# One routed tile fewer, earlier slot placement, the last hidden transpose placed inside a down product, and a fifth output tile prepared ahead in the recurrent stage

A Trainium2 kernel in raw Bass, reviewed for correctness before it was run.

## The reference

~~~python
import numpy as np
import jax
import jax.numpy as jnp
def _softmax(x, axis=-1):
    return jax.nn.softmax(x, axis=axis)
def _gelu(x):
    return jax.nn.gelu(x, approximate=True)
def _silu(x):
    return jax.nn.silu(x)
def _sigmoid(x):
    return jax.nn.sigmoid(x)
def _layernorm(x, axis=-1, eps=1e-05):
    m = jnp.mean(x, axis=axis, keepdims=True)
    v = jnp.var(x, axis=axis, keepdims=True)
    return (x - m) / jnp.sqrt(v + eps)
def _scatter_add(tgt, idx, src, axis=0):
    return tgt.at[idx].add(src)
def _segment_sum(src, seg, n):
    return jax.ops.segment_sum(src, seg, n)
kernel_name = 'mk_adaln_ffn_d2_seqx_r2_535917'
def setup_inputs(seed: int=0):
    np.random.seed(seed)
    _w = jnp.asarray
    def _rec_inputs():
        import jax
        import jax.numpy as jnp
        _rk = jax.random.key(seed)
        x = -0.0002928 + 1 * jax.random.normal(jax.random.fold_in(_rk, 1), (32, 128, 512), jnp.float32)
        _lenS = 128 - jax.random.randint(jax.random.fold_in(_rk, 7), (32,), 0, max(1, 128 // 4) + 1, jnp.int32)
        _lenS2 = 128 - jax.random.randint(jax.random.fold_in(_rk, 8), (32,), 0, max(1, 128 // 4) + 1, jnp.int32)
        cond_1024 = 0.000887014 + 1.03683 * jax.random.normal(jax.random.fold_in(_rk, 11), (32, 512), jnp.float32)
        itok_BxS_2_50255 = jax.random.randint(jax.random.fold_in(_rk, 12), (32, 128), 2, 25128, jnp.int32)
        return (x, cond_1024, itok_BxS_2_50255)
    x, cond_1024, itok_BxS_2_50255 = _rec_inputs()
    def _L0_cond_setup():
        import jax, jax.numpy as jnp
        import numpy as np
        TOP_K = 2
        N_EXPERTS = 8
        N_SHARED = 1
        EPS = 1e-09
        key = jax.random.key(seed)
        ks = jax.random.split(key, 10)
        B, T, d = (2, 1024, 512)
        h_s, h_r, E = (1024, 256, N_EXPERTS)
        return {'x': jax.random.normal(ks[0], (B, T, d), jnp.float32), 't_emb': jax.random.normal(ks[1], (B, d), jnp.float32), 'router_w': jax.random.normal(ks[2], (E, d), jnp.float32) * 0.01, 'router_t_w': jax.random.normal(ks[3], (E, d), jnp.float32) * 0.01, 'router_bias': jnp.zeros((E,), jnp.float32), 'sw1': jax.random.normal(ks[4], (h_s, d), jnp.float32) * 0.02, 'sw3': jax.random.normal(ks[5], (h_s, d), jnp.float32) * 0.02, 'sw2': jax.random.normal(ks[6], (d, h_s), jnp.float32) * 0.02, 'rw1': jax.random.normal(ks[7], (E, h_r, d), jnp.float32) * 0.02, 'rw2': jax.random.normal(ks[8], (E, d, h_r), jnp.float32) * 0.02}
    _L0_cond_all = _L0_cond_setup()
    _L0_cond_in = {k: v for k, v in _L0_cond_all.items() if k in ('router_w', 'router_t_w', 'router_bias', 'sw1', 'sw3', 'sw2', 'rw1', 'rw2')}
    del _L0_cond_all
    def _L0_ffn_setup():
        import jax, jax.numpy as jnp
        import numpy as np
        B, S, H = (8, 2048, 512)
        NAV = 128
        E = 8
        F = 2 * H
        key = jax.random.key(seed)
        ks = jax.random.split(key, 12)
        def w(k, shape, fan_in):
            return jax.random.normal(k, shape, dtype=jnp.float32) / np.sqrt(fan_in)
        return {'hidden_states': jax.random.normal(ks[0], (B, S, H), dtype=jnp.float32), 'Wp1': w(ks[1], (H, NAV), H), 'bp1': jnp.zeros((NAV,), jnp.float32), 'Wp2': w(ks[2], (NAV, E), NAV), 'bp2': jnp.zeros((E,), jnp.float32), 'W1': w(ks[3], (E, H, F), H), 'b1': jnp.zeros((E, F), jnp.float32), 'W2': w(ks[4], (E, F, H), F), 'b2': jnp.zeros((E, H), jnp.float32), 'Wo': w(ks[5], (H, H), H), 'bo': jnp.zeros((H,), jnp.float32)}
    _L0_ffn_all = _L0_ffn_setup()
    _L0_ffn_in = {k: v for k, v in _L0_ffn_all.items() if k in ('Wp1', 'bp1', 'Wp2', 'bp2', 'W1', 'b1', 'W2', 'b2', 'Wo', 'bo')}
    del _L0_ffn_all
    def _L1_cond_setup():
        import jax, jax.numpy as jnp
        import numpy as np
        HASH_PRIME = 5099
        MIN_CAPACITY = 4
        key = jax.random.key(seed)
        ks = jax.random.split(key, 8)
        B, T, D, F, E = (8, 1024, 512, 1024, 16)
        return {'x': jax.random.normal(ks[0], (B, T, D), dtype=jnp.float32), 'token_ids': jax.random.randint(ks[1], (B, T), 0, 50257, dtype=jnp.int32), 'shift_state': jax.random.normal(ks[2], (B, D), dtype=jnp.float32), 'time_maa_k': jax.random.uniform(ks[3], (D,), dtype=jnp.float32), 'time_maa_r': jax.random.uniform(ks[4], (D,), dtype=jnp.float32), 'w_recept': jax.random.normal(ks[5], (D, D), dtype=jnp.float32) * 0.02, 'w_key': jax.random.normal(ks[6], (E, D, F), dtype=jnp.float32) * 0.02, 'w_value': jax.random.normal(ks[7], (E, F, D), dtype=jnp.float32) * 0.02}
    _L1_cond_all = _L1_cond_setup()
    _L1_cond_in = {k: v for k, v in _L1_cond_all.items() if k in ('time_maa_k', 'time_maa_r', 'w_recept', 'w_key', 'w_value')}
    del _L1_cond_all
    def _L1_ffn_setup():
        import jax, jax.numpy as jnp
        import numpy as np
        from jax import lax
        T, B, I, M, O = (128, 64, 512, 512, 512)
        def _xavier(key, shape):
            fan_out, fan_in = shape
            limit = float(np.sqrt(6.0 / (fan_in + fan_out)))
            return jax.random.uniform(key, shape, jnp.float32, -limit, limit)
        key = jax.random.key(seed)
        ks = jax.random.split(key, 9)
        x = jax.random.normal(ks[0], (T, B, I), jnp.float32)
        return {'x': x, 'wf': _xavier(ks[1], (M, I)), 'uf': _xavier(ks[2], (M, M)), 'bf': jnp.zeros((M,), jnp.float32), 'wi': _xavier(ks[3], (M, I)), 'ui': _xavier(ks[4], (M, M)), 'bi': jnp.zeros((M,), jnp.float32), 'wc': _xavier(ks[5], (M, I)), 'uc': _xavier(ks[6], (M, M)), 'bc': jnp.zeros((M,), jnp.float32), 'wo': _xavier(ks[7], (O, I)), 'uo': _xavier(ks[8], (O, M)), 'bo': jnp.zeros((O,), jnp.float32), 'in_c': jnp.zeros((M,), jnp.float32)}
    _L1_ffn_all = _L1_ffn_setup()
    _L1_ffn_in = {k: v for k, v in _L1_ffn_all.items() if k in ('wf', 'uf', 'bf', 'wi', 'ui', 'bi', 'wc', 'uc', 'bc', 'wo', 'uo', 'bo', 'in_c')}
    del _L1_ffn_all
    return {'x': x, 'cond_1024': cond_1024, 'itok_BxS_2_50255': itok_BxS_2_50255, 'L0_cond_router_w': _L0_cond_in['router_w'], 'L0_cond_router_t_w': _L0_cond_in['router_t_w'], 'L0_cond_router_bias': _L0_cond_in['router_bias'], 'L0_cond_sw1': _L0_cond_in['sw1'], 'L0_cond_sw3': _L0_cond_in['sw3'], 'L0_cond_sw2': _L0_cond_in['sw2'], 'L0_cond_rw1': _L0_cond_in['rw1'], 'L0_cond_rw2': _L0_cond_in['rw2'], 'L0_ffn_Wp1': _L0_ffn_in['Wp1'], 'L0_ffn_bp1': _L0_ffn_in['bp1'], 'L0_ffn_Wp2': _L0_ffn_in['Wp2'], 'L0_ffn_bp2': _L0_ffn_in['bp2'], 'L0_ffn_W1': _L0_ffn_in['W1'], 'L0_ffn_b1': _L0_ffn_in['b1'], 'L0_ffn_W2': _L0_ffn_in['W2'], 'L0_ffn_b2': _L0_ffn_in['b2'], 'L0_ffn_Wo': _L0_ffn_in['Wo'], 'L0_ffn_bo': _L0_ffn_in['bo'], 'L1_cond_time_maa_k': _L1_cond_in['time_maa_k'], 'L1_cond_time_maa_r': _L1_cond_in['time_maa_r'], 'L1_cond_w_recept': _L1_cond_in['w_recept'], 'L1_cond_w_key': _L1_cond_in['w_key'], 'L1_cond_w_value': _L1_cond_in['w_value'], 'L1_ffn_wf': _L1_ffn_in['wf'], 'L1_ffn_uf': _L1_ffn_in['uf'], 'L1_ffn_bf': _L1_ffn_in['bf'], 'L1_ffn_wi': _L1_ffn_in['wi'], 'L1_ffn_ui': _L1_ffn_in['ui'], 'L1_ffn_bi': _L1_ffn_in['bi'], 'L1_ffn_wc': _L1_ffn_in['wc'], 'L1_ffn_uc': _L1_ffn_in['uc'], 'L1_ffn_bc': _L1_ffn_in['bc'], 'L1_ffn_wo': _L1_ffn_in['wo'], 'L1_ffn_uo': _L1_ffn_in['uo'], 'L1_ffn_bo': _L1_ffn_in['bo'], 'L1_ffn_in_c': _L1_ffn_in['in_c']}
def reference(x, cond_1024, itok_BxS_2_50255, L0_cond_router_w, L0_cond_router_t_w, L0_cond_router_bias, L0_cond_sw1, L0_cond_sw3, L0_cond_sw2, L0_cond_rw1, L0_cond_rw2, L0_ffn_Wp1, L0_ffn_bp1, L0_ffn_Wp2, L0_ffn_bp2, L0_ffn_W1, L0_ffn_b1, L0_ffn_W2, L0_ffn_b2, L0_ffn_Wo, L0_ffn_bo, L1_cond_time_maa_k, L1_cond_time_maa_r, L1_cond_w_recept, L1_cond_w_key, L1_cond_w_value, L1_ffn_wf, L1_ffn_uf, L1_ffn_bf, L1_ffn_wi, L1_ffn_ui, L1_ffn_bi, L1_ffn_wc, L1_ffn_uc, L1_ffn_bc, L1_ffn_wo, L1_ffn_uo, L1_ffn_bo, L1_ffn_in_c):
    import jax
    import jax.numpy as jnp
    def _L0_cond_ref(x, t_emb, router_w, router_t_w, router_bias, sw1, sw3, sw2, rw1, rw2):
        import jax, jax.numpy as jnp
        import numpy as np
        TOP_K = 2
        N_EXPERTS = 8
        N_SHARED = 1
        EPS = 1e-09
        B, T, C = x.shape
        N = B * T
        x_flat = x.reshape(N, C)
        shared_out = jnp.einsum('nh,dh->nd', jax.nn.silu(x_flat @ sw1.T) * (x_flat @ sw3.T), sw2)
        t_bias = t_emb @ router_t_w.T
        t_bias_flat = jnp.broadcast_to(t_bias[:, None, :], (B, T, N_EXPERTS)).reshape(N, N_EXPERTS)
        s = jax.nn.sigmoid((x_flat @ router_w.T + t_bias_flat).astype(jnp.float32))
        sel_scores = s + router_bias
        _, topk_idx = jax.lax.top_k(sel_scores, TOP_K)
        s_sel = jnp.take_along_axis(s, topk_idx, axis=1)
        denom = jnp.sum(s_sel, axis=1, keepdims=True)
        gates = jnp.where(denom > EPS, s_sel / (denom + EPS), 1.0 / TOP_K).astype(x.dtype)
        combine = jnp.sum(gates[:, :, None] * jax.nn.one_hot(topk_idx, N_EXPERTS, dtype=x.dtype), axis=1)
        H = jax.nn.gelu(jnp.einsum('nd,ehd->enh', x_flat, rw1), approximate=False)
        O = jnp.einsum('enh,edh->end', H, rw2)
        routed_out = jnp.einsum('end,ne->nd', O, combine)
        out = (shared_out + routed_out) / (N_SHARED + TOP_K)
        return out.reshape(B, T, C)
    def _L0_ffn_ref(hidden_states, Wp1, bp1, Wp2, bp2, W1, b1, W2, b2, Wo, bo):
        import jax, jax.numpy as jnp
        import numpy as np
        B, S, H = (8, 2048, 512)
        NAV = 128
        E = 8
        F = 2 * H
        last = hidden_states[:, -1, :]
        logits = jax.nn.gelu(last @ Wp1 + bp1, approximate=False) @ Wp2 + bp2
        action_probs = jax.nn.softmax(logits, axis=-1)
        sel = jnp.argmax(action_probs, axis=-1)
        w1 = W1[sel]
        w2 = W2[sel]
        h = jax.nn.gelu(jnp.einsum('bsh,bhf->bsf', hidden_states, w1) + b1[sel][:, None, :], approximate=False)
        reasoned = jnp.einsum('bsf,bfh->bsh', h, w2) + b2[sel][:, None, :]
        out = reasoned @ Wo + bo
        return hidden_states + 0.3 * out
    def _L1_cond_ref(x, token_ids, shift_state, time_maa_k, time_maa_r, w_recept, w_key, w_value):
        import jax, jax.numpy as jnp
        import numpy as np
        HASH_PRIME = 5099
        MIN_CAPACITY = 4
        B, T, D = x.shape
        E = w_key.shape[0]
        N = B * T
        C = max(MIN_CAPACITY, N // E)
        xprev = jnp.concatenate([shift_state[:, None, :], x[:, :-1]], axis=1)
        dxprev = xprev - x
        xk = x + dxprev * time_maa_k
        xr = x + dxprev * time_maa_r
        e_idx = token_ids.reshape(N).astype(jnp.int32) * HASH_PRIME % E
        onehot = (e_idx[:, None] == jnp.arange(E, dtype=jnp.int32)[None, :]).astype(jnp.int32)
        pos = jnp.take_along_axis(jnp.cumsum(onehot, axis=0), e_idx[:, None], axis=1)[:, 0] - 1
        keep = pos < C
        slot = jnp.where(keep, e_idx * C + pos, E * C)
        xk_flat = xk.reshape(N, D)
        buf = jnp.zeros((E * C + 1, D), dtype=x.dtype).at[slot].set(xk_flat)
        expert_in = buf[:E * C].reshape(E, C, D)
        h = jnp.square(jax.nn.relu(jnp.einsum('ecd,edf->ecf', expert_in, w_key)))
        expert_out = jnp.einsum('ecf,efd->ecd', h, w_value)
        out_pad = jnp.concatenate([expert_out.reshape(E * C, D), jnp.zeros((1, D), dtype=x.dtype)], axis=0)
        y = out_pad[slot].reshape(B, T, D)
        r = jax.nn.sigmoid(jnp.einsum('btd,ed->bte', xr, w_recept))
        return r * y
    def _L1_ffn_ref(x, wf, uf, bf, wi, ui, bi, wc, uc, bc, wo, uo, bo, in_c):
        import jax, jax.numpy as jnp
        import numpy as np
        from jax import lax
        T, B, I, M, O = (128, 64, 512, 512, 512)
        def _xavier(key, shape):
            fan_out, fan_in = shape
            limit = float(np.sqrt(6.0 / (fan_in + fan_out)))
            return jax.random.uniform(key, shape, jnp.float32, -limit, limit)
        batch = x.shape[1]
        c0 = jnp.broadcast_to(in_c, (batch, in_c.shape[0]))
        def step(c, xt):
            ft = jax.nn.sigmoid(xt @ wf.T + c @ uf.T + bf)
            it = jax.nn.sigmoid(xt @ wi.T + c @ ui.T + bi)
            gt = jnp.tanh(xt @ wc.T + c @ uc.T + bc)
            c = ft * c + it * gt
            return (c, None)
        c_final, _ = lax.scan(step, c0, x)
        h = jnp.tanh(jnp.einsum('tbi,oi->tbo', x, wo) + c_final @ uo.T + bo)
        return h
    x = x + _L0_ffn_ref(_L0_cond_ref(x, cond_1024, L0_cond_router_w, L0_cond_router_t_w, L0_cond_router_bias, L0_cond_sw1, L0_cond_sw3, L0_cond_sw2, L0_cond_rw1, L0_cond_rw2), L0_ffn_Wp1, L0_ffn_bp1, L0_ffn_Wp2, L0_ffn_bp2, L0_ffn_W1, L0_ffn_b1, L0_ffn_W2, L0_ffn_b2, L0_ffn_Wo, L0_ffn_bo)
    x = x + _L1_ffn_ref(_L1_cond_ref(x, itok_BxS_2_50255, cond_1024, L1_cond_time_maa_k, L1_cond_time_maa_r, L1_cond_w_recept, L1_cond_w_key, L1_cond_w_value), L1_ffn_wf, L1_ffn_uf, L1_ffn_bf, L1_ffn_wi, L1_ffn_ui, L1_ffn_bi, L1_ffn_wc, L1_ffn_uc, L1_ffn_bc, L1_ffn_wo, L1_ffn_uo, L1_ffn_bo, L1_ffn_in_c)
    return x
_drawn_inputs = setup_inputs
def setup_inputs(seed=0):
    import zlib
    import numpy as np
    out = dict(_drawn_inputs(seed))
    spreads = {'L0_cond_router_bias': (0.0, 0.434),
     'L0_ffn_bp1': (0.0, 0.1),
     'L0_ffn_bp2': (0.0, 0.1),
     'L0_ffn_b1': (0.0, 0.568),
     'L0_ffn_b2': (0.0, 0.268),
     'L0_ffn_bo': (0.0, 0.27),
     'L1_ffn_bf': (0.0, 0.1),
     'L1_ffn_bi': (0.0, 0.302),
     'L1_ffn_bc': (0.0, 0.1),
     'L1_ffn_bo': (0.0, 0.1),
     'L1_ffn_in_c': (0.0, 0.305)}
    factors = {'cond_1024': 3.667,
     'L0_cond_router_w': 5.308,
     'L0_cond_router_t_w': 3.873,
     'L0_ffn_Wp1': 3.877,
     'L0_ffn_W1': 8.0,
     'L0_ffn_W2': 3.856,
     'L1_cond_time_maa_r': 8.0,
     'L1_cond_w_recept': 4.668,
     'L1_ffn_wf': 8.0,
     'L1_ffn_wi': 8.0}
    for name, (base, spread) in spreads.items():
        noise = np.random.default_rng([zlib.crc32(name.encode()), seed]).standard_normal(out[name].shape)
        drawn = base * np.exp(spread * noise) if base else spread * noise
        out[name] = jnp.asarray(drawn.astype(out[name].dtype))
    for name, factor in factors.items():
        out[name] = (out[name] * factor).astype(out[name].dtype)
    return out
~~~

## The kernel before

This version passed the check below.

Parts that the change does not touch are left out, as marked.

~~~python
import concourse.bass as bass
from concourse import mybir
from contextlib import ExitStack
FP32 = mybir.dt.float32
FP32R = mybir.dt.float32r
BF16 = mybir.dt.bfloat16
I32 = mybir.dt.int32
U32 = mybir.dt.uint32
ALU = mybir.AluOpType
ACT = mybir.ActivationFunctionType
AX = mybir.AxisListType.X
P = 128
NB = 32
NTOK = NB * P
D = 512
DC = D // P
HS = 1024
HC = HS // P
HR = 256
RC = HR // P
ER = 8
EH = 16
CAP = NTOK // EH
RT = 2 * NTOK // P + ER
NSLOT = RT * P
SLOT1, SLOT2, SLOTH, GATE1, GATE2, TOKEN = range(6)
REC = 6
EARLY = 5
ROUTED_BYTES = ER * 4 * HS * 4
AHEAD_BYTES = 4 * D * 4
UNITS = 6
STATE_BYTES = (2 * D + 2 * UNITS * HS + 2 * D + D) * 4
EPS = 1e-9
DVE_BIG = 3.0e38
NW = 3
CHECKED = (40, 48, 56, 64, RT)
CHOICE_BYTES = DC * D * 4
FIRST_BYTES = (D + 16) * 4
HALF_BYTES = NW * DC * 2 * HS * 4
# ... lines 40 to 43 left out
def wait_apart(eng, sem, n):
    if isinstance(n, int) and n <= 0:
        return
    eng.wait_ge(sem, n)
    eng.nop(nofuse=True)
def software_pipeline(eng, tiles, stages, unroll=1):
    depth = max(lag for lag, _ in stages)
    head = -(-(depth + unroll) // unroll) * unroll
    def step(j, par, block=None):
        for lag, stage in stages:
            i = j - lag
            n = (par - lag) % unroll
            if not isinstance(i, int):
                stage(*((i, n, block + (par - lag - n) // unroll) if unroll > 1 else (i,)))
            elif 0 <= i < tiles:
# ... lines 59 to 64 left out
    for j in range(tiles, tiles + depth):
        step(j, j % unroll)
def straight(tiles, stages):
    for j in range(tiles + max(lag for lag, _ in stages)):
        for lag, stage in stages:
            if 0 <= j - lag < tiles:
                stage(j - lag)
def product(pe, out, a, w, first, last):
    (a_hi, a_lo), (w_hi, w_lo) = a, w
    pe.matmul(out, a_hi, w_hi, start=first, stop=False, skip_group_check=True)
    pe.matmul(out, a_hi, w_lo, start=False, stop=False, skip_group_check=True)
    return pe.matmul(out, a_lo, w_hi, start=False, stop=last, skip_group_check=True)
def sems(nc, ctx, prefix, names):
    own = {n[1:]: nc.alloc_semaphore(prefix + n[1:]) for n in names.split() if n[0] == "~"}
    names = " ".join(n for n in names.split() if n[0] != "~")
    made = {n: ctx.enter_context(nc.semaphore(prefix + n)) for n in names.split()}
# ... lines 81 to 90 left out
def stage_shared(nc, ins, d, keep):
    G = 8
    TG = NB // G
    NU = 12
    d["w"] = nc.dram_tensor("mid_w", [2 * ER + 2, P, DC, 2, HS], FP32, kind="Internal").ap()
    raw_experts = ins["rw"].rearrange("e p (l n) -> p e l n", l=2)
    keep["table"] = nc.alloc_sbuf_tensor("table", [1, 4, NB], I32, side="right")
    keep["rec"] = nc.alloc_sbuf_tensor("first_rec", [P, REC], I32, side="right")
    keep["unused_by"] = nc.alloc_sbuf_tensor("unused_by", [1, 2, len(CHECKED)], I32, side="right")
# ... lines 100 to 111 left out
    with ExitStack() as ctx:
        right = lambda n, s, t=FP32: ctx.enter_context(nc.sbuf_tensor("s1_" + n, s, t, side="right"))
        sb = lambda n, s, t=FP32: ctx.enter_context(nc.sbuf_tensor("s1_" + n, s, t))
        ps = lambda n, s, t=FP32: ctx.enter_context(nc.psum_tensor("s1_" + n, s, t))
        S = sems(nc, ctx, "s1_", "const ~hash_const ~late_const ~x_in0 ~x_in1 logits_t logits_sum logits bias_ps bias "
# ... lines 117 to 167 left out
        NPAIR = 2 * TG
# ... lines 169 to 185 left out
        COLUMNS = ((0, 0), (0, 1), (1, 0), (1, 1))
# ... lines 187 to 202 left out
        PARTS = [(w, k) for w in ("w1", "w2") for k in range(DC)]
        NPART = len(PARTS)
        POINTS = HC + TG
# ... lines 206 to 256 left out
        def _(pool):
# ... lines 258 to 262 left out
            for dst, src, name in ((ids[:], ins["ids"], "hash_const"),
# ... lines 264 to 266 left out
                pool.dma_start(dst, src).then_inc(S[name], 16)
            pool.dma_start(d["hash_out"][NTOK:NTOK + 1, :], zero[0:1, :]).then_inc(S["zero_out"], 16)
            for i in range(NB):
                pool.wait_ge(S["gu"], 3 + i * (HC - 3) // NB)
# ... lines 271 to 280 left out
        def _(act):
# ... lines 282 to 338 left out
            def routed_hi(e):
                act.wait_ge(S["gu"], G * HC)
                act.wait_ge(S[f"rw_in{e}"], 16)
                act.activation(keep["w"][:, e, :, 0], keep["w_raw"][e][:, :, 1], ACT.Copy).then_inc(S["rw_hi"], 1)
            def o_out(g):
                for m in range(TG):
                    if g == G - 1:
# ... lines 346 to 348 left out
                    act.wait_ge(S["mm2"], g * TG + m + 1)
                    wait_for(act, S[f"o_out{m % 2}"], (g * (TG // 2) + m // 2) * 16)
                    if g == 0 and m == 0:
                        act.wait_ge(S["logits"], G)
# ... lines 353 to 355 left out
                    act.wait_ge(S["o_ready"], g * TG + m + 1)
                    act.dma_start(d["shared"][g * TG + m], o_sb[:, m % 2]).then_inc(S[f"o_out{m % 2}"], 16)
            for k in range(DC):
                split_first(k)
# ... lines 360 to 367 left out
        def _(dve):
# ... lines 369 to 450 left out
            gate = [col[:, 4], col[:, 5]]
            def choose(c):
                one = (oh1[:, 0:ER], oh2)[c]
                if c == 0:
# ... lines 455 to 480 left out
            def slots():
# ... lines 482 to 503 left out
                for c, one in ((0, oh1[:, 0:ER]), (1, oh2)):
                    op(dve.tensor_tensor(t2[:, 0:ER], slot, one, ALU.mult))
                    op(dve.tensor_reduce(col[:, c], t2[:, 0:ER].rearrange("p e i -> p i e"), AX, ALU.add))
                    (op, lambda x: signal(x, "rec_done"))[c](dve.tensor_copy(rec[:, :, SLOT1 + c], col[:, c]))
            def places():
                for c in range(2):
                    op(dve.tensor_scalar(hid, rec[:, :, SLOT1 + c], 7, None, ALU.arith_shift_right))
                    op(dve.tensor_copy(place[:, c, 0], hid))
                    op(dve.tensor_scalar(hid, rec[:, :, SLOT1 + c], P - 1, None, ALU.bitwise_and))
                    op(dve.tensor_copy(place[:, c, 1], hid))
                op(dve.tensor_tensor(tile_ge, tile_no[:], end[:, None, :].to_broadcast([P, RT, ER]), ALU.is_ge))
                op(dve.tensor_reduce(tile_e[:], tile_ge, AX, ALU.add))
                op(dve.tensor_scalar(keep["route"][0:1, 1], tile_e[0:1], float(ER - 1), None, ALU.min))
# ... lines 517 to 583 left out
            add_bias(6)
            add_bias(7)
            hidden(0, 5)
            choose(0)
            hidden(0, 6)
            choose(1)
            hidden(0, 7)
            hidden(0, 8)
            gates()
            slots()
            x_lo(1)
            for point in range(HC, POINTS):
                if is_part(0, point):
                    part_lo(part_at(0, point))
            places()
            for g in range(1, G):
                for c in range(HC + 1):
                    hidden(g, c)
                    if c > 0 and is_part(g, c - 1):
                        part_lo(part_at(g, c - 1))
                    if g == 1 and c > TG:
                        one_hots(c - TG - 1)
                    elif g == 2:
                        if c == 1:
                            add_list(0)
                        if c == 6:
                            add_list(1)
# ... lines 611 to 620 left out
                if g + 1 < G:
                    x_lo(g + 1)
                for point in range(HC, POINTS):
                    if is_part(g, point):
                        part_lo(part_at(g, point))
            add_list(G - 1)
            dve.wait_ge(S["list_sum"], G)
# ... lines 628 to 634 left out
        def _(pe):
# ... lines 636 to 684 left out
            def list_tokens(l, g):
# ... lines 686 to 688 left out
                for n in range(NPAIR):
                    mm = pe.matmul(aux_ps[:, 0:2 * RT], in_tile[:, n], tile_of[:, n].rearrange("p v t -> p (v t)"),
                                   start=(n == 0), stop=(n == NPAIR - 1))
                mm.then_inc(S["list_ps"], 1)
            def rank():
# ... lines 694 to 696 left out
                pe.matmul(ranks_ps[:, 256:512], same_part[:], flat8, start=True, stop=True, skip_group_check=True)
                pe.matmul(others_ps, other_part[:], flat8, start=True, stop=True).then_inc(S["pe_rank"], 1)
            def down(g, lists=0):
                first = isinstance(g, int) and g == 0
                if first:
# ... lines 702 to 725 left out
            pe.wait_ge(S["hash_members"], 1)
            pe.matmul(aux_ps[:, :], ones[:], flat, start=True, stop=True).then_inc(S["pe_rank"], 1)
            score_t(1)
            turn_scores(0)
            pe.wait_ge(S["hash_total_read"], 1)
            pe.matmul(aux_ps[:, :], tri[:], flat, start=True, stop=True).then_inc(S["pe_rank"], 1)
            for c in range(2, 5):
                gate_up(0, c, c + 1)
# ... lines 734 to 759 left out
def stage_routed(nc, ins, d, keep):
    with ExitStack() as ctx:
        sb = lambda n, s, t=FP32: ctx.enter_context(nc.sbuf_tensor("s2_" + n, s, t))
        ps = lambda n, s, t=FP32: ctx.enter_context(nc.psum_tensor("s2_" + n, s, t))
        S = sems(nc, ctx, "s2_", "w_in5 w_in6 w_in7 w_hi w_lo wo_in0 wo_in1 wo_hi wo_lo tx x_hi x_lo mm1 "
# ... lines 765 to 768 left out
        E = keep["early"]
# ... lines 770 to 775 left out
        ctx.enter_context(nc.sbuf_tensor("s2_loaded_ahead", [P, (ROUTED_BYTES + AHEAD_BYTES) // 4], FP32, side="right"))
        right = lambda n, s, t=FP32: ctx.enter_context(nc.sbuf_tensor("s2_" + n, s, t, side="right"))
        NI = 4
# ... lines 779 to 786 left out
        WO_AT = (5, 10)
        CHOICE = 2
# ... lines 789 to 791 left out
        LATE = [(e, layer) for e in range(EARLY, ER) for layer in range(2)]
        LATE_AT = 2
# ... lines 794 to 826 left out
        def _(sp):
            for e in range(EARLY, ER):
                sp.dma_start(w_raw[e][:, :, 1], raw_experts[:, e]).then_inc(S[f"w_in{e}"], 16)
            for n in range(2):
                sp.wait_ge(E[f"o_out{n}"], 16 * NB // 2)
            sp.dma_start(wo_raw[:], ins["square"][0]).then_inc(S["wo_in0"], 16)
            for dst, src in ((wp1[:], ins["wp1"]), (wp2[:], ins["wp2"]), (bp1[:], ins["bp1"]),
# ... lines 834 to 836 left out
            def store(i):
                sp.wait_ge(S["o_ready"], i + 1)
                sp.dma_start(d["routed"][i * P:(i + 1) * P], o_sb[:, i % NI]).then_inc(S[f"o_out{i % NI}"], 16)
            def load(i):
                if i == WO_AT[0] + DC - 1:
# ... lines 842 to 877 left out
        def _(pool):
            for i in range(NI, RT):
# ... lines 880 to 883 left out
                if i == ER + 2 * NI + 2 + CHOICE:
                    pool.wait_ge(S["rec_in"], 16)
                    pool.wait_ge(S["wo_lo"], 2 * DC)
                    for n in range(NI):
                        pool.wait_ge(S[f"o_out{n}"], 16 * ER // NI)
                    for n, slot in enumerate((SLOT1, SLOT2)):
                        pool.indirect_dma_start(routed[n], None, d["routed"][0:ER * P],
# ... lines 891 to 893 left out
        def _(act):
# ... lines 895 to 906 left out
            def o_copy(i):
                act.wait_ge(S["mm2"], i + 1)
                wait_for(act, S[f"o_out{i % NI}"], i // NI * 16)
                act.activation(o_sb[:, i % NI], o_ps[i % 2][:], ACT.Copy).then_inc(S["o_ready"], 1)
            def late_hi(i):
# ... lines 912 to 916 left out
            def wo_hi(i):
                if i in wo_piece:
# ... lines 919 to 921 left out
                    act.activation(keep["wo_hi"][:, m, k], quarter(wo_raw)[:, k], ACT.Copy).then_inc(S["wo_hi"], 1)
            def choose(i):
                i -= CHOICE
                if i == CHECKED[0] + 4:
# ... lines 926 to 935 left out
        def _(dve):
# ... lines 937 to 1018 left out
            def next_runs():
                op(dve.tensor_reduce(later, pairs, AX, ALU.max))
                signal(dve.tensor_tensor(table[0:1, 2], later, order[:, 2], ALU.mult), "ordered")
            def choose(i):
                i -= CHOICE
                if i == 18:
# ... lines 1025 to 1044 left out
                if i == 33:
                    next_runs()
            straight(RT, [(1, x_lo_), (2, h_lo), (0, late_lo), (3, wo_lo), (0, choose)])
        @block.tensor
        def _(pe):
            now = {}
            CHOSEN = {20: "turned_read", 22: "nav_gelu", 24: "logits_read", 28: "key_read"}
            def find_weights(i):
                now[i] = i if i < ER else pe.value_load(slots[0:1, i:i + 1], min_val=0, max_val=ER - 1)
            def weights(i, layer, part, c):
                return w[:, bass.ds(now[i], 1), layer, part, c].rearrange("p o n -> p (o n)")
            def turn_x(i):
                pe.wait_ge(E[f"tile_in{i % NI}"], i // NI * 16 + 16)
                wait_for(pe, S["x_lo"], i - 1)
                for k in range(DC):
                    mm = pe.transpose(tx_ps[i % 2][:, k], x[:, i % NI, k * P:(k + 1) * P], ident[:])
                mm.then_inc(S["tx"], 1)
            def up(i):
                pe.wait_ge(S["x_lo"], i + 1)
                if EARLY <= i < ER:
# ... lines 1065 to 1067 left out
                    c = slice(k * HR, (k + 1) * HR)
                    mm = product(pe, h_ps[i % 2][:], (x_hi[:, i % 2, k], x_lo[:, i % 2, k]),
                                 (weights(i, 0, 0, c), weights(i, 0, 1, c)), k == 0, k == DC - 1)
                mm.then_inc(S["mm1"], 1)
            def turn_h(i):
                pe.wait_ge(S["gelu"], i + 1)
                wait_for(pe, S["h_lo"], i - 1)
                if i + 2 - CHOICE in CHOSEN:
                    pe.wait_ge(S[CHOSEN[i + 2 - CHOICE]], 1)
                for k in range(RC):
                    mm = pe.transpose(th_ps[i % 2][:, k], h[:, i % 2, k * P:(k + 1) * P], ident[:])
                mm.then_inc(S["th"], 1)
            def down(i):
                pe.wait_ge(S["h_lo"], i + 1)
                if EARLY <= i < ER:
                    pe.wait_ge(S["w_lo"], 2 * (i - EARLY) + 2)
                wait_for(pe, S["o_ready"], i - 1)
                for k in range(RC):
                    c = slice(k * D, (k + 1) * D)
                    mm = product(pe, o_ps[i % 2][:], (ht_hi[:, i % 2, k], ht_lo[:, i % 2, k]),
                                 (weights(i, 1, 0, c), weights(i, 1, 1, c)), k == 0, k == RC - 1)
                mm.then_inc(S["mm2"], 1)
                if i + 2 < RT:
                    find_weights(i + 2)
            def choose(i):
                i -= CHOICE
                if i == 19:
                    pe.wait_ge(S["y_ready"], 1)
                    for k in range(DC):
                        mm = pe.transpose(turned_ps[:, k], y[:, k * P:(k + 1) * P], ident[0:NB, 0:NB])
                    mm.then_inc(S["turned"], 1)
                if i == 21:
                    pe.wait_ge(S["turned_read"], 1)
                    for k in range(DC):
                        mm = pe.matmul(nav_ps, wp1[:, k], y_t[:, k], start=(k == 0), stop=(k == DC - 1),
                                       skip_group_check=True)
                    mm.then_inc(S["nav"], 1)
                if i == 23:
                    pe.wait_ge(S["nav_gelu"], 1)
                    pe.matmul(logit_ps, nav[:], wp2[:], start=True, stop=True, skip_group_check=True
                              ).then_inc(S["logits"], 1)
                if i == 27:
                    pe.wait_ge(S["key"], 1)
                    pe.transpose(key_ps, c[:, 5:6], ident[0:NB, 0:NB]).then_inc(S["key_turned"], 1)
            for i in range(2):
                find_weights(i)
            straight(RT, [(2, up), (3, down), (2, turn_h), (0, turn_x), (0, choose)])
def stage_choose(nc, ins, d, keep):
    return
def stage_ffn(nc, ins, d, keep):
    with ExitStack() as ctx:
        sb = lambda n, s, t=FP32: ctx.enter_context(nc.sbuf_tensor("s4_" + n, s, t))
        ps = lambda n, s, t=FP32: ctx.enter_context(nc.psum_tensor("s4_" + n, s, t))
        S = sems(nc, ctx, "s4_", "rec_in1 hrec_in0 hrec_in1 ~routed1_in ~routed2_in b1_in b2_in "
                 "w1_in0 w1_in1 w2_in00 w2_in01 w2_in10 w2_in11 "
                 "part_y y base x_plus_y ty y_hi y_lo half_y half_ty half_y_hi half_y_lo h_ps h_add gelu th h_hi "
                 "h_lo mm2 z_add tz z_hi z_lo mmo x1 x1_out prev_in dx k_part xk r_part xr ~xk_sent txr xr_hi "
                 "xr_lo mmr r_ready ~r_out hashed_in hashed_hi shift shifted ~first_hash0 ~first_hash1")
        R = keep["routed"]
        S = S | {n: R["s4_" + n] for n in ("rec_in0", "shared_in", "x_in", "params_in", "first_w10", "first_w11", "first_w20", "first_w21")}
# ... lines 1128 to 1133 left out
        right = lambda n, s, t=FP32: ctx.enter_context(nc.sbuf_tensor("s4_" + n, s, t, side="right"))
# ... lines 1135 to 1180 left out
        is_last = lambda i: isinstance(i, int) and i == NB - 1
        block = ctx.enter_context(nc.Block(no_gpsimd_drain=True))
        def batch(eng, i):
            return eng.value_load(order[0:1, 1, bass.ds(i, 1)], min_val=0, max_val=NB - 1)
# ... lines 1185 to 1243 left out
                    for m in range(2):
                        sp.dma_start(keep["s5_x"][:, m], d["hash_in"][m * P:(m + 1) * P]).then_inc(S[f"first_hash{m}"], 16)
                sp.wait_ge(S["r_ready"], i + 1)
                sp.dma_start(d["r"][b], r[:]).then_inc(S["r_out"], 16)
            software_pipeline(sp, NB, [(0, load_rec), (2, load_b2), (1, load_b1), (3, store_x1),
                                       (0, load_shared), (0, load_x), (5, store_r)], 2)
            sp.wait_ge(S["x1_out"], 16 * NB)
        @block.gpsimd
        def _(pool):
            def gather(i, n, turn):
                if isinstance(i, int) and i == 0:
                    for m in range(4):
                        pool.wait_ge(R[f"o_out{m}"], 16 * RT // 4)
                pool.wait_ge(S[f"rec_in{n}"], turn * 16 + 16)
                for k, slot in enumerate((SLOT1, SLOT2)):
                    wait_apart(pool, S[("part_y", "y")[k]], i)
                    pool.indirect_dma_start(routed[k][:], None, d["routed"],
                                            bass.IndirectOffsetOnAxis(rec[:, n, slot:slot + 1].bitcast(U32), 0)
                                            ).then_inc(S[f"routed{k + 1}_in"], 16)
            def add_base(i, n, turn):
                pool.wait_ge(S["x_in"], i * 16 + 16)
                pool.wait_ge(S["y"], i + 1)
                wait_for(pool, S["base"], i)
                pool.tensor_tensor(base_part[:], x[:], y[:], ALU.add).then_inc(S["x_plus_y"], 1)
                pool.wait_ge(S["x_plus_y"], i + 1)
                wait_for(pool, S["x1"], i - 1)
                pool.tensor_tensor(base[:, n], base_part[:], bo[:], ALU.add).then_inc(S["base"], 1)
            def mix(i, n, turn):
                if not (isinstance(i, int) and i == NB - 1):
                    pool.wait_ge(S["prev_in"], i * 48 + 48)
                    pool.tensor_tensor(dx[:], prev[:], x1[:], ALU.subtract).then_inc(S["dx"], 1)
# ... lines 1275 to 1286 left out
                pool.indirect_dma_start(d["hash_in"], bass.IndirectOffsetOnAxis(hrec[:, n, SLOTH:SLOTH + 1].bitcast(U32), 0),
                                        xk[:], None, bounds_check=NTOK - 1, oob_is_err=False).then_inc(S["xk_sent"], 16)
            software_pipeline(pool, NB, [(0, gather), (1, add_base), (3, mix)], 2)
        @block.scalar
# ... lines 1291 to 1474 left out
        def _(pe):
# ... lines 1476 to 1478 left out
            def find_weights(i, n, turn):
                now["up"], now["down"] = slot(pe, 0, i), slot(pe, 1, i)
            def up(m):
                def stage(i, n, turn):
                    if m == 0:
# ... lines 1484 to 1499 left out
                return stage
            def turn_h(m):
                def stage(i, n, turn):
                    pe.wait_ge(S["gelu"], 2 * i + m + 1)
# ... lines 1504 to 1518 left out
            def turn_y(i, n, pair):
# ... lines 1520 to 1526 left out
                turn(y, "y", ty_ps, "y_lo", 0, "ty")(i, n, pair)
            def down(i, n, turn):
                wait_for(pe, S["z_add"], i)
                for k in range(HC):
# ... lines 1531 to 1563 left out
            def shift_last(i, n, turn):
                if is_last(i):
# ... lines 1566 to 1569 left out
                    pe.matmul(z_ps[:], shift[:], x1[:], start=True, stop=False)
                    pe.matmul(z_ps[:], ident[0:1, :], prev[0:1, :], start=False, stop=True).then_inc(S["shifted"], 1)
            software_pipeline(pe, NB, [
                (1, find_weights), (1, up(0)), (2, turn(z, "z_add", tz_ps, "xr_lo", 1, "tz")), (1, up(1)), (1, turn_h(0)),
# ... lines 1574 to 1576 left out
def stage_hashed(nc, ins, d, keep):
    with ExitStack() as ctx:
        sb = lambda n, s, t=FP32: ctx.enter_context(nc.sbuf_tensor("s5_" + n, s, t))
        ps = lambda n, s, t=FP32: ctx.enter_context(nc.psum_tensor("s5_" + n, s, t))
        S = sems(nc, ctx, "s5_", "w1_in w2_in w1_hi w1_lo w2_hi w2_lo tx0 tx1 x_hi0 x_hi1 x_lo0 x_lo1 "
# ... lines 1582 to 1585 left out
        F = keep["ffn"]
        S = S | {f"x_in{m}": F[f"first_hash{m}"] for m in range(2)}
# ... lines 1588 to 1595 left out
        right = lambda n, s, t=FP32: ctx.enter_context(nc.sbuf_tensor("s5_" + n, s, t, side="right"))
        GP = 3 * DC * D // EH
# ... lines 1598 to 1610 left out
        NST = 4
        staged = right("staged", [P, NST, HS])
        w2_lo = sb("w2_lo", [P, DC, HS], FP32R)
        NQ = 4
# ... lines 1615 to 1627 left out
        def _(sp):
# ... lines 1629 to 1642 left out
            def store(m):
                def stage(e):
                    sp.wait_ge(S[f"o_ready{m}"], e + 1)
                    sp.dma_start(d["hash_out"][bass.ds(e * CAP + m * P, P)], o_sb[m][:]).then_inc(S[f"o_out{m}"], 16)
                return stage
            def load_ahead(e):
# ... lines 1649 to 1671 left out
        def _(act):
# ... lines 1673 to 1703 left out
            def out(m):
                def stage(e):
                    act.wait_ge(S["mm2"], 2 * e + m + 1)
                    wait_for(act, S[f"o_out{m}"], e * 16)
                    act.activation(o_sb[m][:], o_ps[m][:], ACT.Copy).then_inc(S[f"o_ready{m}"], 1)
                return stage
# ... lines 1710 to 1786 left out
        def _(pe):
            def turn_x(m):
                def stage(e):
                    pe.wait_ge(S[f"x_in{m}"], e * 16 + 16)
# ... lines 1791 to 1794 left out
                return stage
            def up(q):
                def stage(e):
                    if q == 0:
# ... lines 1799 to 1808 left out
                return stage
            def down(m):
                def stage(e):
                    wait_for(pe, S[f"o_ready{m}"], e)
# ... lines 1813 to 1830 left out
def stage_recurrent(nc, ins, d, keep, out):
    with ExitStack() as ctx:
        sb = lambda n, s, t=FP32: ctx.enter_context(nc.sbuf_tensor("s6_" + n, s, t))
        ps = lambda n, s, t=FP32: ctx.enter_context(nc.psum_tensor("s6_" + n, s, t))
        S = sems(nc, ctx, "s6_", "params_in wo_in wo_hi wo_lo rec_in ~y_in r_in r_sig x2 tx x_raw x_hi x_lo xpart "
                 "gates added acted ig fc c tc c_hi c_lo late_in uo_in ct_ready const_ps const "
                 "p_hi p_lo p_ps p_add p_tanh x1_in0 x1_in1 x1_in2 x1_in3 p_out out0 out1 out2 out3")
        H = keep["hashed"]
        ctx.enter_context(nc.sbuf_tensor("s6_loaded_ahead", [P, STATE_BYTES // 4], FP32, side="right"))
        NG = 3
        G_G, G_I, G_F = range(NG)
# ... lines 1842 to 1862 left out
        NO = 4
        EARLY_P = 3
        c_x1 = [bias[:, 0], bias[:, 1], bias[:, 2], gate[:, 0]]
        p_out = [r[:], y[:], gate[:, 1], c[:]]
        p_sum = [x2[:], gate[:, 2]]
        p_ps = [g_ps[n % 2][n // 2][:] for n in range(NO)]
        block = ctx.enter_context(nc.Block(no_gpsimd_drain=True))
        @block.sync
        def _(sp):
# ... lines 1872 to 1886 left out
            def load_x1(i, n, turn):
                wait_for(sp, S["p_out"], i - NO + 1)
                sp.dma_start(c_x1[n], d["x1"][i]).then_inc(S[f"x1_in{n}"], 16)
            def store(i, n, turn):
                sp.wait_ge(S["p_out"], i + 1)
                sp.dma_start(out[i], p_out[n]).then_inc(S[f"out{n}"], 16)
            sp.wait_ge(S["c"], NB)
            software_pipeline(sp, NB, [(0, load_x1), (3, store)], NO)
            for n in range(NO):
                sp.wait_ge(S[f"out{n}"], 16 * NB // NO)
        @block.gpsimd
        def _(pool):
# ... lines 1899 to 1908 left out
            for m in range(2):
                pool.wait_ge(H[f"o_out{m}"], 16 * EH)
            fetch(0)
            with pool.Fori(1, NB) as i:
                fetch(i)
        @block.scalar
        def _(act):
            def r_sigmoid(i):
                wait_for(act, S["r_in"], i * 16)
                act.activation(r[:], r[:], ACT.Sigmoid).then_inc(S["r_sig"], 1)
            def x_parts(i, n, turn):
                act.wait_ge(S["tx"], i + 1)
                act.activation(x2t[:, i], tx_ps[:], ACT.Copy).then_inc(S["x_raw"], 1)
                act.wait_ge(S["x_raw"], i + 1)
                wait_apart(act, S["xpart"], (i - 1) * NG)
                act.activation(x_hi[:, n], x2t[:, i], ACT.Copy).then_inc(S["x_hi"], 1)
            def gates(i, n, turn):
                for g, f in ((G_G, ACT.Tanh), (G_I, ACT.Sigmoid), (G_F, ACT.Sigmoid)):
                    act.wait_ge(S["added"], i * NG + g + 1)
                    act.activation(gate[:, g], gate[:, g], f).then_inc(S["acted"], 1)
            def p_hi(i, n, turn, early=False):
                if isinstance(i, int) and i < NO and not early:
                    return
                wait_apart(act, S["p_ps"], i - 1)
                act.activation(x_hi[:, n], x2t[:, i], ACT.Copy).then_inc(S["p_hi"], 1)
            def before_output(i, n, turn):
                if isinstance(i, int) and i == NB - 1:
                    act.wait_ge(S["wo_in"], 16)
                    act.wait_ge(S["xpart"], NB * NG)
                    act.activation(wo_hi.rearrange("p k n -> p (k n)"), raw[:].rearrange("p u n -> p (u n)"),
                                   ACT.Copy).then_inc(S["wo_hi"], 1)
                    act.wait_ge(S["x_raw"], NB)
                    for t in range(2):
                        p_hi(t, t, 0, early=True)
            def c_part(s):
                if isinstance(s, int) and s == NB:
                    return
                act.wait_ge(S["tc"], s)
                act.activation(c_hi[:], tc_ps[:], ACT.Copy).then_inc(S["c_hi"], 1)
            software_pipeline(act, NB, [
                (0, lambda i, n, turn: r_sigmoid(i)), (2, before_output), (2, gates),
                (2, lambda i, n, turn: c_part(i + 1)), (0, x_parts)], 2)
            p_hi(2, 0, 1, early=True)
            act.wait_ge(S["tc"], NB)
            act.activation(ct[:], tc_ps[:].rearrange("p k n -> p (k n)"), ACT.Copy).then_inc(S["ct_ready"], 1)
            p_hi(3, 1, 1, early=True)
            def p_tanh(i, n, turn):
                act.wait_ge(S["p_add"], i + 1)
                act.activation(p_sum[n], p_sum[n], ACT.Tanh).then_inc(S["p_tanh"], 1)
            software_pipeline(act, NB, [(0, p_hi), (2, p_tanh)], 2)
        @block.vector
        def _(dve):
            def x_lo_(i, n, turn):
                dve.wait_ge(S["x_hi"], i + 1)
                dve.tensor_tensor(x_lo[:, n], x2t[:, i], x_hi[:, n], ALU.subtract).then_inc(S["x_lo"], 1)
            def gates(i, n, turn):
                if isinstance(i, int) and i == 0:
                    dve.wait_ge(S["params_in"], 48)
                for g in (G_G, G_I, G_F):
# ... lines 1968 to 1976 left out
                dve.tensor_tensor(gate[:, G_F], gate[:, G_F], c[:], ALU.mult).then_inc(S["fc"], 1)
                dve.wait_ge(S["ig"], i + 1)
                dve.wait_ge(S["fc"], i + 1)
                wait_for(dve, S["tc"], i)
                dve.tensor_tensor(c[:], gate[:, G_F], gate[:, G_I], ALU.add).then_inc(S["c"], 1)
            def p_lo(i, n, turn, early=False):
                if isinstance(i, int) and i < EARLY_P and not early:
                    return
                n = n % 2
                dve.wait_ge(S["p_hi"], i + 1)
                dve.tensor_tensor(x_lo[:, n], x2t[:, i], x_hi[:, n], ALU.subtract).then_inc(S["p_lo"], 1)
            def p_lo_rest(i, n, turn):
                if not isinstance(i, int) or i > EARLY_P:
                    p_lo(i, n, turn)
            def before_output(i, n, turn):
                if isinstance(i, int) and i == NB - 1:
                    dve.wait_ge(S["wo_hi"], 1)
                    dve.tensor_tensor(wo_lo.rearrange("p k n -> p (k n)"), raw[:].rearrange("p u n -> p (u n)"),
                                      wo_hi.rearrange("p k n -> p (k n)"), ALU.subtract).then_inc(S["wo_lo"], 1)
                    for t in range(2):
                        p_lo(t, t, 0, early=True)
            def c_part(s):
                if isinstance(s, int) and s == NB:
                    return
                dve.wait_ge(S["c_hi"], s)
                dve.tensor_tensor(c_lo[:], tc_ps[:], c_hi[:], ALU.subtract).then_inc(S["c_lo"], 1)
            software_pipeline(dve, NB, [(2, before_output), (2, gates), (2, lambda i, n, turn: c_part(i + 1)), (0, x_lo_)], 2)
            p_lo(2, 2, 0, early=True)
            p_lo(3, 3, 0)
            dve.wait_ge(S["late_in"], 16)
            dve.wait_ge(S["const_ps"], 1)
            dve.tensor_tensor(bo[:], g_ps[0][2][:], bo[:], ALU.add).then_inc(S["const"], 1)
            dve.wait_ge(S["const"], 1)
            def p_add(i, n, turn):
                dve.wait_ge(S["p_ps"], i + 1)
                wait_for(dve, S["p_out"], i - 1)
                dve.tensor_tensor(p_sum[n % 2], p_ps[n], bo[:], ALU.add).then_inc(S["p_add"], 1)
            def p_out_(i, n, turn):
                dve.wait_ge(S["p_tanh"], i + 1)
                dve.wait_ge(S[f"x1_in{n}"], turn * 16 + 16)
                wait_for(dve, S[f"out{n}"], turn * 16)
                dve.tensor_tensor(p_out[n], p_sum[n % 2], c_x1[n], ALU.add).then_inc(S["p_out"], 1)
            software_pipeline(dve, NB, [(2, p_add), (0, p_lo_rest), (3, p_out_)], NO)
        @block.tensor
        def _(pe):
            def turn_x(i, n, turn):
                pe.wait_ge(S["x2"], i + 1)
                wait_for(pe, S["x_raw"], i)
# ... lines 2025 to 2027 left out
            def x_part(gs):
                def stage(i, n, turn):
                    pe.wait_ge(S["x_lo"], i + 1)
                    for g in gs:
                        wait_for(pe, S["added"], (i - 2) * NG + g + 1)
                        for k in range(DC):
                            at_zero = isinstance(i, int) and i == 0
                            mm = product(pe, g_ps[n][g][:], (x_hi[:, n, k], x_lo[:, n, k]),
                                         (wx_hi[:, g, k], wx_lo[:, g, k]), k == 0 and not at_zero,
                                         k == DC - 1 and at_zero)
                        mm.then_inc(S["xpart"], 1)
# ... lines 2039 to 2053 left out
            def turn_c(s):
# ... lines 2055 to 2058 left out
                mm.then_inc(S["tc"], 1)
            def p(i, n, turn, early=False):
                if isinstance(i, int) and i < EARLY_P and not early:
                    return
                pe.wait_ge(S["p_lo"], i + 1)
                wait_for(pe, S["p_add"], i - NO + 1)
                if isinstance(i, int) and i == NO - 1:
                    pe.wait_ge(S["added"], (NB - 1) * NG + G_I + 1)
                for k in range(DC):
# ... lines 2068 to 2070 left out
            def first_outputs(i, n, turn):
                if isinstance(i, int) and i == NB - 1:
                    pe.wait_ge(S["wo_lo"], 1)
                    pe.wait_ge(S["added"], i * NG + 1)
                    for t in range(2):
                        p(t, t, 0, early=True)
            def turn_first(first):
                def stage(i, n, turn):
                    if first == (isinstance(i, int) and i == 1) and not (isinstance(i, int) and i == 0):
                        turn_x(i, n, turn)
                return stage
            first_c_part([(G_G, range(DC)), (G_I, range(DC)), (G_F, range(DC // 2))])
            turn_x(0, 0, 0)
            first_c_part([(G_F, range(DC // 2, DC))])
            software_pipeline(pe, NB, [
                (2, c_part), (1, x_part((0, 1))), (2, first_outputs), (2, lambda i, n, turn: turn_c(i + 1)),
                (0, turn_first(True)), (1, x_part((2,))),
                (0, turn_first(False))], 2)
            p(2, 2, 0, early=True)
            pe.wait_ge(S["ct_ready"], 1)
            pe.wait_ge(S["uo_in"], 16)
# ... lines 2092 to 2094 left out
            mm.then_inc(S["const_ps"], 1)
            software_pipeline(pe, NB, [(1, p)], NO)
SHAPES = {
    "x_rows": ([NTOK, D], FP32), "xt_groups": ([8, P, NB // 8, DC, P], FP32),
    "ids": ([P, NB], I32), "cond_t": ([P, DC, NB], FP32), "rt_w": ([P, DC, ER], FP32), "r_w": ([P, DC, ER], FP32),
    "r_bias": ([ER], FP32), "rw": ([ER, P, DC * HR + RC * D], FP32), "sw": ([12, P, HS], FP32),
# ... lines 2101 to 2163 left out
def build(nc, ins, out):
    with ExitStack() as ctx:
        dram = lambda n, s, t=FP32: nc.dram_tensor("mid_" + n, s, t, kind="Internal").ap()
# ... lines 2167 to 2170 left out
        keep = {"ident": ctx.enter_context(nc.sbuf_tensor("ident", [P, P], FP32)),
                "route": ctx.enter_context(nc.sbuf_tensor("route", [P, 2, RT], I32)),
                "order": ctx.enter_context(nc.sbuf_tensor("order", [1, 3, NB], I32))}
        stage_shared(nc, ins, d, keep)
        with ExitStack() as two:
            for n in ("wo_hi", "wo_lo"):
                keep[n] = two.enter_context(nc.sbuf_tensor(n, [P, 2, DC, D], FP32R))
# ... lines 2178 to 2180 left out
        with ExitStack() as two:
            for n in ("wx_hi", "wx_lo"):
                keep[n] = two.enter_context(nc.sbuf_tensor(n, [P, 3, DC, D], FP32R))
            stage_hashed(nc, ins, d, keep)
            stage_recurrent(nc, ins, d, keep, out)
def kernel(**inputs):
# ... lines 2187 to 2192 left out
    ins = {n: nc.dram_tensor("in_" + n, shape, dtype, kind="ExternalInput").ap() for n, (shape, dtype) in SHAPES.items()}
    out = nc.dram_tensor("out", [NB, P, D], FP32, kind="ExternalOutput").ap()
# ... lines 2195 to 2197 left out
~~~

## The change

The routed stage drops one tile, because 8192 routed rows over eight experts fill at most 71 tiles of 128. The last hidden transpose moves between the two halves of the preceding down product, so that its evacuation overlaps matmul work, and `places()` runs one part earlier. In the recurrent stage the high and low parts of output tile 4 are prepared before the steady pipeline starts. The pipelined stages are then meant to skip that tile.

~~~diff
--- before.py
+++ after.py
@@ -20,9 +20,9 @@
 RC = HR // P
 ER = 8
 EH = 16
 CAP = NTOK // EH
-RT = 2 * NTOK // P + ER
+RT = 2 * NTOK // P + ER - 1
 NSLOT = RT * P
 SLOT1, SLOT2, SLOTH, GATE1, GATE2, TOKEN = range(6)
 REC = 6
 EARLY = 5
@@ -592,11 +592,12 @@
             gates()
             slots()
             x_lo(1)
             for point in range(HC, POINTS):
+                if point == POINTS - 1:
+                    places()
                 if is_part(0, point):
                     part_lo(part_at(0, point))
-            places()
             for g in range(1, G):
                 for c in range(HC + 1):
                     hidden(g, c)
                     if c > 0 and is_part(g, c - 1):
@@ -1076,14 +1077,19 @@
                     pe.wait_ge(S[CHOSEN[i + 2 - CHOICE]], 1)
                 for k in range(RC):
                     mm = pe.transpose(th_ps[i % 2][:, k], h[:, i % 2, k * P:(k + 1) * P], ident[:])
                 mm.then_inc(S["th"], 1)
+            def turn_h_(i):
+                if i < RT - 1:
+                    turn_h(i)
             def down(i):
                 pe.wait_ge(S["h_lo"], i + 1)
                 if EARLY <= i < ER:
                     pe.wait_ge(S["w_lo"], 2 * (i - EARLY) + 2)
                 wait_for(pe, S["o_ready"], i - 1)
                 for k in range(RC):
+                    if i == RT - 2 and k == RC - 1:
+                        turn_h(RT - 1)
                     c = slice(k * D, (k + 1) * D)
                     mm = product(pe, o_ps[i % 2][:], (ht_hi[:, i % 2, k], ht_lo[:, i % 2, k]),
                                  (weights(i, 1, 0, c), weights(i, 1, 1, c)), k == 0, k == RC - 1)
                 mm.then_inc(S["mm2"], 1)
@@ -1110,9 +1116,9 @@
                     pe.wait_ge(S["key"], 1)
                     pe.transpose(key_ps, c[:, 5:6], ident[0:NB, 0:NB]).then_inc(S["key_turned"], 1)
             for i in range(2):
                 find_weights(i)
-            straight(RT, [(2, up), (3, down), (2, turn_h), (0, turn_x), (0, choose)])
+            straight(RT, [(2, up), (3, down), (2, turn_h_), (0, turn_x), (0, choose)])
 def stage_choose(nc, ins, d, keep):
     return
 def stage_ffn(nc, ins, d, keep):
     with ExitStack() as ctx:
@@ -1252,9 +1258,9 @@
         def _(pool):
             def gather(i, n, turn):
                 if isinstance(i, int) and i == 0:
                     for m in range(4):
-                        pool.wait_ge(R[f"o_out{m}"], 16 * RT // 4)
+                        pool.wait_ge(R[f"o_out{m}"], 16 * ((RT + 3 - m) // 4))
                 pool.wait_ge(S[f"rec_in{n}"], turn * 16 + 16)
                 for k, slot in enumerate((SLOT1, SLOT2)):
                     wait_apart(pool, S[("part_y", "y")[k]], i)
                     pool.indirect_dma_start(routed[k][:], None, d["routed"],
@@ -1926,9 +1932,9 @@
                 for g, f in ((G_G, ACT.Tanh), (G_I, ACT.Sigmoid), (G_F, ACT.Sigmoid)):
                     act.wait_ge(S["added"], i * NG + g + 1)
                     act.activation(gate[:, g], gate[:, g], f).then_inc(S["acted"], 1)
             def p_hi(i, n, turn, early=False):
-                if isinstance(i, int) and i < NO and not early:
+                if isinstance(i, int) and i <= NO and not early:
                     return
                 wait_apart(act, S["p_ps"], i - 1)
                 act.activation(x_hi[:, n], x2t[:, i], ACT.Copy).then_inc(S["p_hi"], 1)
             def before_output(i, n, turn):
@@ -1951,8 +1957,9 @@
             p_hi(2, 0, 1, early=True)
             act.wait_ge(S["tc"], NB)
             act.activation(ct[:], tc_ps[:].rearrange("p k n -> p (k n)"), ACT.Copy).then_inc(S["ct_ready"], 1)
             p_hi(3, 1, 1, early=True)
+            p_hi(4, 0, 2, early=True)
             def p_tanh(i, n, turn):
                 act.wait_ge(S["p_add"], i + 1)
                 act.activation(p_sum[n], p_sum[n], ACT.Tanh).then_inc(S["p_tanh"], 1)
             software_pipeline(act, NB, [(0, p_hi), (2, p_tanh)], 2)
@@ -1985,9 +1992,9 @@
                 n = n % 2
                 dve.wait_ge(S["p_hi"], i + 1)
                 dve.tensor_tensor(x_lo[:, n], x2t[:, i], x_hi[:, n], ALU.subtract).then_inc(S["p_lo"], 1)
             def p_lo_rest(i, n, turn):
-                if not isinstance(i, int) or i > EARLY_P:
+                if not isinstance(i, int) or i > NO:
                     p_lo(i, n, turn)
             def before_output(i, n, turn):
                 if isinstance(i, int) and i == NB - 1:
                     dve.wait_ge(S["wo_hi"], 1)
@@ -2002,8 +2009,9 @@
                 dve.tensor_tensor(c_lo[:], tc_ps[:], c_hi[:], ALU.subtract).then_inc(S["c_lo"], 1)
             software_pipeline(dve, NB, [(2, before_output), (2, gates), (2, lambda i, n, turn: c_part(i + 1)), (0, x_lo_)], 2)
             p_lo(2, 2, 0, early=True)
             p_lo(3, 3, 0)
+            p_lo(4, 0, 1)
             dve.wait_ge(S["late_in"], 16)
             dve.wait_ge(S["const_ps"], 1)
             dve.tensor_tensor(bo[:], g_ps[0][2][:], bo[:], ALU.add).then_inc(S["const"], 1)
             dve.wait_ge(S["const"], 1)
~~~

## The check

The check is the build for the chip, then a run in the instruction-level simulator with its race detector on. The run must end, and the outputs must be finite and agree with the reference within bounds. The ways it can end:

A. it passes
B. a data race: two accesses to the same memory (SBUF, PSUM or DRAM) that nothing orders, a PSUM bank conflict among them
C. a semaphore race: a wait that different increments can meet, or an increment or clear that is not ordered with a wait and can change what the wait sees
D. deadlock or hang: instructions wait on each other for ever, whether the build finds the cycle, the simulator stops, or the run times out
E. NaN or inf turns up in an output or on the way
F. wrong values: finite, but they differ from the reference by more than the check allows
G. a read of memory that was never written or still holds another tile's data, or an access out of bounds
H. the build refuses the kernel: no space, an operand or instruction that the hardware rules do not allow, or a check of the builder such as low-precision accumulation
I. the chip stops the program with an error

## The review, before the run

**Tile count.** The sum of ceil(n_e/128) over 8 experts with total 8192 is at most 64 + 7 = 71. An empty expert that keeps its reserved first tile does not exceed that. RT = 71 therefore holds every row. `16 * ((RT + 3 - m) // 4)` gives 18, 18, 18 and 17 stores. These match i % 4 over 0..70, so the gather waits can be met. `2 * RT` = 142 columns fit a PSUM bank. Uses of RT in the omitted lines are a small residual risk.

**`places()`.** It reads `rec`, which `slots()` filled on the same engine several instructions earlier. Nothing shown in it needs the one `part_lo` that it overtakes. The consumers (`one_hots`, `add_list`) still come later.

**`turn_h(RT - 1)` inside `down(RT - 2)`.**
- `up(RT - 1)` is already issued, so gelu can complete as long as the scalar engine runs gelu(70) before `o_copy(69)`. The placement of `down` between `up` and `turn_h` suggests that order, but the line is omitted.
- `down` has already waited for `h_lo` ≥ 70, so `th_ps` is free.
- The open accumulation is in `o_ps`, [P, 512] fp32, a whole bank. By the Trainium skill's page "PSUM — Partial Sum Buffer", a starting matmul clears written-bits only in the bank it writes, so the partial sum survives.
- `ht_hi[:, 0]` was last read by `down(68)`, which precedes it on the engine.

**Recurrent output tiles, the least trusted place.** `p_hi(4, 0, 2, early=True)` is issued before the pipeline. The pipelined call is meant to be suppressed by `if isinstance(i, int) and i <= NO and not early: return`. The scalar engine's pipeline is `[(0, p_hi), (2, p_tanh)], 2`, so depth = 2 and unroll = 2. That makes `head = -(-(2 + 2) // 2) * 2` = 4.

Before the runtime loop only j = 0..3 run, with j a Python integer. Trip j = 4 should be the first trip of the runtime loop, where `i` is an expression and `isinstance(i, int)` is false. The old bound `i < NO` fitted that head exactly. The new bound skips nothing more, so `p_hi(4)` runs twice.

The vector pipeline differs: depth 3, unroll 4, head 8. There i = 4 is an integer and `i > NO` really skips it, so `p_lo(4)` runs once.

Consequences in numbers:
- The early `p_hi(4)` brings `p_hi` to 5, and its repeat brings it to 6. Tile 5 brings it to 7, and the total is 33 instead of 32.
- The repeat writes `x_hi[:, 0]` after waiting only for `p_ps` ≥ 3. Tensor-engine `p(4)` reads `x_hi[:, 0]` once `p_lo` ≥ 5 and `p_add` ≥ 1, and signals `p_ps` = 5. Nothing orders that read against the second write.
- `p_lo(4)` itself is safe from the repeat. `p_tanh(1)` waits for `p_add` ≥ 2, which the vector engine issues after `p_lo(4)`.
- `p_lo(5)` waits for `p_hi` ≥ 6, which the repeat now satisfies. The real `p_hi(5)` writes `x_hi[:, 1]` after `p_ps` ≥ 4, and `p_lo(5)` follows `p_add(3)`, which also needs `p_ps` ≥ 4. The read and the write are unordered.
- Every later tile is off by one in the same way: the low part can subtract a high part two tiles old.

The extra increments only release waits early, so no hang follows. All increments of `p_hi` come from one engine in order, so this is unordered memory access rather than ambiguous increments. Values could also go wrong, but the race detector should report first.

**Intended early work.** The first `p_hi(4)` waits for `p_ps` ≥ 3, so `p(2)` has finished with `x_hi[:, 0]`. `p_lo(4, 0, 1)` inherits that order for `x_lo[:, 0]`. `p(4)` waits for `p_add` ≥ 1 before reusing `p_ps[0]`. These are sound.

Chances: A 8, B 77, C 4, D 5, E 1, F 3, G 1, H 1, I 0.

Forecast: B

## The result

The version failed with a data race.

~~~text
RaceCondition: Single-core race (core 0)
WRITE(s6_x_hi) without proper synchronization with prior op READ(s6_x_hi) which is PE instruction #12151, but this WRITE is only synchronized with PE instructions through #12137.
Prior Instruction I-22882 :  PE Matmult out=[dt.float32@s6_g0_0_set:[[512, 128], [1, 512]]] in=[dt.float32r@wx_lo_set:[[6144, 128], [1, 512]], dt.float32r@s6_x_hi_set:[[1024, 128], [1, 128]]] start_tensor_calc=False stop_tensor_calc=False tile_size=(128, 128) tile_position=(0, 0) 
Current Instruction I-21887 : ACT Activation out=[dt.float32r@s6_x_hi_set:[[1024, 128], [1, 512]]] in=[dt.float32@s6_x2t_set:R[Activation_tmp_21885][[16384, 128], [1, 512]], 0, 1, 0] func=ActivationFunctionType.Copy  update:S[s6_p_hi]++1
~~~

## Why

**The lines.** The change prepares output tile 4 before the scalar engine's last pipeline with `p_hi(4, 0, 2, early=True)`. It relies on `if isinstance(i, int) and i <= NO and not early:` to skip tile 4 inside that pipeline. The test works only where `i` is a Python integer.

The call is `software_pipeline(act, NB, [(0, p_hi), (2, p_tanh)], 2)`, so depth is 2 and unroll is 2. The line `head = -(-(depth + unroll) // unroll) * unroll` gives 4. The integer trips before the runtime loop are 0 to 3, and tile 4 is the first trip of that loop, where `isinstance(i, int)` is false. `p_hi(4)` is therefore issued twice. The old bound `i < NO` stopped at tile 3, exactly the head.

**The message.** The racing write increments `S[s6_p_hi]` and reads `s6_x2t` at an address in `R[Activation_tmp_21885]`. It is thus the runtime-loop form of `p_hi`.

The prior read is a matmul of `s6_x_hi` against `wx_lo` into `s6_g0_0`, with start and stop both False. That fits the second matmul of `product` in a tile whose bank is `p_ps[0]`, that is `g_ps[0][0]`, tile 4 here. It requires the output weights to occupy `wx_lo`, and that line is left out.

The numbers agree if only matmuls are counted and `p` makes DC = 4 products of three:
- Before the repeat, the scalar engine has run `p_tanh(1)`, which waits for `p_add` ≥ 2. The vector engine counts `p_add` only after `dve.wait_ge(S["const_ps"], 1)`. The write is therefore ordered after the constant's last matmul, taken as #12137.
- `p(3)` is then #12138 to #12149, and `p(4)` starts at #12150. #12151 is its second matmul, at k = 0.
- The repeat's own wait, `wait_apart(act, S["p_ps"], i - 1)`, asks for 3. That covers `p(2)`, which precedes the constant.

`p(4)` needs only `p_lo` ≥ 5, met by the early `p_lo(4, 0, 1)`, and `p_add` ≥ 1. Nothing holds the second write of `x_hi[:, 0]` away from its reads.

**Further consequence.** `p_hi` ends at 33 instead of 32. `p_lo(5)` waits for 6, which the repeat already supplies, so it may read `x_hi[:, 1]` before `p_hi(5)` writes it. Later tiles are off by one in the same way. This follows from the code; the run stopped earlier.

**The vector side.** Its pipeline has depth 3 and unroll 4, so its head is 8. There `i > NO` does skip tile 4.

**Repair, not run.** Give the scalar pipeline the vector engine's unroll, with the buffer index reduced:

`software_pipeline(act, NB, [(0, lambda i, n, turn: p_hi(i, n % 2, turn)), (2, lambda i, n, turn: p_tanh(i, n % 2, turn))], NO)`

Depth 2 and unroll 4 give head 8, so tile 4 is an integer and is skipped. `p_hi` then counts to 32, and both the overwrite and the off-by-one go. This removes the cause and does not merely quiet the detector.

The other way is to undo this stage's edits: restore `i < NO` and `i > EARLY_P`, and delete both early tile-4 calls. That is the stage as it stood in the version that passed.

**Unrelated lines.** The edits to `RT`, `places()`, `turn_h_`, `down` and `gather` play no part. The run does not clear their values, since no output was compared. It also does not settle why #12151 is named and not #12150, which reads the same operand.

## On a chip

Possibly: the page "Trainium Architecture — The Big Picture" says that engines run in parallel and that unsynchronised access to the same memory is a real hazard. The reported overwrite puts the same tile-4 values in place again, so by itself it may change nothing, but by the code the extra `p_hi` increment lets `p_lo(5)` and later tiles subtract a stale high part, which can give wrong outputs. No chip run is shown.

## The review in hindsight

The review named the fault and the letter. The deciding step was to compute the head of each engine's pipeline separately: 4 on the scalar engine and 8 on the vector engine. From that it saw that "The new bound skips nothing more, so `p_hi(4)` runs twice." It then named the pair that the tool reports, the second write of `x_hi[:, 0]` against the reads of `p(4)`.

One refinement is possible. The review put the repeat's ordering at "after waiting only for `p_ps` ≥ 3". The scalar engine has also passed `p_tanh(1)`, which carries it past the constant's matmuls. Counted that way, the gap from #12137 to #12151 comes out at the second matmul of `p(4)`. The conclusion is unchanged. The review also did not note that the repeat writes the same values, so the danger to results lies in the shifted count.

## What to carry to other kernels

When work is hoisted out of a software pipeline and a Python `isinstance(i, int)` test is to skip it inside, compute how many trips are unrolled for that call's own depth and unroll. Do this on every engine: the same tile can be an integer on one and a runtime index on another. Then total the increments of the stage's semaphore, because, where each tile is meant to add one, a count above the number of tiles points to a repeated write and to waits that can release early.
